# A change to a kernel

A Trainium2 kernel in Tile for eight cores. Each change is traced through the code before it is run; then its result is given, and at the end why.

## The inputs

From the reference program:

~~~python
kernel_name = 'mk_decoder_postln_d1_seqx_r8_0e14db'
~~~

The reference program's inputs, by name, type and shape, before any split over the cores:

~~~text
x: bfloat16 [32, 56, 128]
ctx_1024: bfloat16 [32, 1500, 128]
L0_attn_w_attn: bfloat16 [128, 384]
L0_attn_b_attn: bfloat16 [384]
L0_attn_w_proj: bfloat16 [128, 128]
L0_attn_b_proj: bfloat16 [128]
L0_xattn_wq: bfloat16 [128, 128]
L0_xattn_wk: bfloat16 [128, 128]
L0_xattn_wv: bfloat16 [128, 128]
L0_xattn_wo: bfloat16 [128, 128]
L0_xattn_rel_bias: bfloat16 [32, 16]
L0_ffn_w1_w: bfloat16 [512, 128]
L0_ffn_w1_s: bfloat16 [512]
L0_ffn_w2_w: bfloat16 [512, 128]
L0_ffn_w2_s: bfloat16 [512]
L0_ffn_h1_w: bfloat16 [512, 512]
L0_ffn_h1_s: bfloat16 [512]
L0_ffn_h2_w: bfloat16 [512, 512]
L0_ffn_h2_s: bfloat16 [512]
L0_ffn_w3_w: bfloat16 [128, 512]
L0_ffn_w3_s: bfloat16 [128]
~~~

## The kernel

This version passes the check below.

~~~python
import ml_dtypes
import numpy as np
import concourse.bass as bass
from concourse import mybir
BF = mybir.dt.bfloat16
F32 = mybir.dt.float32
I32 = mybir.dt.int32
ET = mybir.EngineType
ACTF = mybir.ActivationFunctionType
ALU = mybir.AluOpType
AX = mybir.AxisListType
NB, T, D, S, H = 4, 56, 128, 1500, 16
NT, P = 12, 125
EPS = 1e-5
CORES = ("core_a", "core_b", "hbm")
def input_shard_spec():
    spec = {
        "x": (CORES, None, None),
        "ctx_1024": (CORES, None, None),
    }
    for n in ("w1", "w2", "h1", "h2", "w3"):
        spec[f"L0_ffn_{n}_w"] = (CORES, None)
        spec[f"L0_ffn_{n}_s"] = (CORES,)
    return spec
def _bucket(rp):
    b = 16 if rp > 0 else 0
    a = abs(rp)
    if a < 8:
        return b + a
    return b + 7 + sum(a >= lim for lim in (8, 12, 16, 23, 32, 46, 64, 91))
def _consts():
    c = np.zeros((128, 362), np.float32)
    c[:, 0:128] = np.eye(128)
    for t in range(112):
        for s in range(112):
            if t // 56 != s // 56 or s > t:
                c[t, 128 + s] = -1e12
    for p in range(128):
        c[p, 240 + (p % 64) // 8] = 1.0
        c[p, 248 + (p // 8) % 2] = 1.0
    for k in range(56):
        c[k, 250 + 56 + k] = 1.0
    o = np.zeros((32, 305), np.float32)
    for k in range(305):
        o[_bucket(k - 55), k] = 1.0
    return c.astype(ml_dtypes.bfloat16), o.astype(ml_dtypes.bfloat16)
def _toep(td, j):
    a = td[:, :]
    return bass.AP(tensor=a.tensor, offset=a.offset + P * j, ap=[[1, P], [305, 16], [1, 56]])
def kernel(tc, ins, outs):
    nc = tc.nc
    c1, c2 = _consts()
    cblob = nc.inline_tensor(c1, name="kconsts")
    oblob = nc.inline_tensor(c2, name="konehot")
    with (
        tc.sbuf_pool(name="cst", bufs=1) as cp,
        tc.sbuf_pool(name="wk", bufs=3) as wp,
        tc.manual_schedule(engines={ET.PE, ET.Activation, ET.DVE}),
    ):
        _body(tc, ins, outs, cp, wp, cblob, oblob)
def _body(tc, ins, outs, cp, wp, cblob, oblob):
    nc = tc.nc
    pe, act, dve, pool, sp = nc.tensor, nc.scalar, nc.vector, nc.gpsimd, nc.sync
    x, ctx = ins["x"], ins["ctx_1024"]
    out = outs[0]
    def sb(shape, name, dt=BF):
        return cp.tile(shape, dt, name=name)
    def load(eng, shape, src, name, dt=BF):
        t = cp.tile(shape, dt, name=name)
        eng.dma_start(out=t[:], in_=src)
        return t
    xn = load(sp, [112, 2, 128], x[:, :, :].rearrange("(j i) t c -> (i t) j c", j=2), "xn")
    cst = load(act, [128, 362], cblob[:, :], "cst")
    brow = load(act, [1, 384], ins["L0_attn_b_attn"][:].unsqueeze(0), "brow")
    rel = sb([32, 2, 16], "rel")
    rtab = ins["L0_xattn_rel_bias"]
    batt = load(pool, [128, 1], ins["L0_attn_b_attn"][256:384].unsqueeze(1), "batt")
    wat = load(sp, [128, 384], ins["L0_attn_w_attn"][:, :], "wat")
    wpj = load(act, [128, 128], ins["L0_attn_w_proj"][:, :], "wpj")
    act.preload_act_table_set("natural_log_exp_and_others")
    bprj = load(pool, [1, 128], ins["L0_attn_b_proj"][:].unsqueeze(0), "bprj")
    pool.dma_start(out=rel[:, 0, :], in_=rtab[:, :])
    pool.dma_start(out=rel[:, 1, :], in_=rtab[31:32, :].to_broadcast([32, 16]))
    ident = cst[:, 0:128]
    id112 = cst[0:112, 0:112]
    mask = cst[0:112, 128:240]
    m8 = cst[:, 240:248]
    mpar = cst[:, 248:250]
    shid = cst[0:56, 250:362]
    ctxn = [sb([P, NT, 128], f"ctxn{b}") for b in range(NB)]
    ctxT = [sb([128, NT * P + 4], f"ctxT{b}") for b in range(NB)]
    kT = [sb([128, NT * P + 4], f"kT{b}") for b in range(NB)]
    vaug = [sb([128, NT, 8, 17], f"vaug{b}") for b in range(NB)]
    qbd = [sb([128, 8, 56], f"qbd{b}") for b in range(NB)]
    def load_ctx(b):
        sp.dma_start(out=ctxn[b][:, 0:2, :], in_=ctx[b, 0:250, :].rearrange("(j p) c -> p j c", p=P))
        sp.dma_start(out=ctxn[b][:, 2:12, :], in_=ctx[b, 250:1500, :].rearrange("(p j) c -> p j c", p=P))
    relx = sb([32, 16], "relx")
    tabr = sb([16, 305], "tabr")
    load_ctx(0)
    wkx = load(sp, [128, 128], ins["L0_xattn_wk"][:, :], "wkx")
    wqx = load(sp, [128, 128], ins["L0_xattn_wq"][:, :], "wqx")
    load_ctx(1)
    wvx = load(sp, [128, 128], ins["L0_xattn_wv"][:, :], "wvx")
    oneh = load(act, [32, 305], oblob[:, :], "oneh")
    w1n = load(sp, [64, 128], ins["L0_ffn_w1_w"][:, :], "w1n")
    w2n = load(sp, [64, 128], ins["L0_ffn_w2_w"][:, :], "w2n")
    h1n = load(sp, [64, 512], ins["L0_ffn_h1_w"][:, :], "h1n")
    h2n = load(sp, [64, 512], ins["L0_ffn_h2_w"][:, :], "h2n")
    w3n = load(sp, [16, 512], ins["L0_ffn_w3_w"][:, :], "w3n")
    load_ctx(2)
    won = load(sp, [128, 128], ins["L0_xattn_wo"][:, :], "won")
    load_ctx(3)
    scl = sb([64, 5], "scl")
    for k, nm in enumerate(("w1", "w2", "h1", "h2", "w3")):
        n = 16 if nm == "w3" else 64
        pool.dma_start(out=scl[0:n, k : k + 1], in_=ins[f"L0_ffn_{nm}_s"][:].unsqueeze(1))
    eps = sb([128, 1], "eps", F32)
    warm = sb([128, 128], "warm")
    dve.memset(warm[:], 0.0)
    dve.memset(eps[:], EPS)
    ones1 = sb([1, 112], "ones1")
    dve.memset(ones1[:], 1.0)
    pool.tensor_tensor(rel[:, 0, :], rel[:, 0, :], rel[:, 1, :], ALU.subtract)
    NW = 30
    wts = [sb([P, H, 64], f"wt{i}") for i in range(NW)]
    for b in range(NB):
        pool.memset(ctxT[b][:, NT * P :], 0.0)
        pool.memset(kT[b][:, NT * P :], 0.0)
    for b in range(NB):
        pool.memset(vaug[b][:, :, :, 16:17], 1.0)
    for i in range(NW):
        pool.memset(wts[i][:, :, 56:64], 1.0)
    sclf = sb([64, 5], "sclf", F32)
    pool.tensor_copy(sclf[:, 0:4], scl[:, 0:4])
    pool.tensor_copy(sclf[0:16, 4:5], scl[0:16, 4:5])
    for k, w in enumerate((w1n, w2n, h1n, h2n, w3n)):
        n = 16 if k == 4 else 64
        pool.tensor_scalar(w[:], w[:], sclf[0:n, k : k + 1], 1.0, ALU.mult, ALU.mult)
    wom = sb([128, 2, 128], "wom")
    mparf = sb([128, 2], "mparf", F32)
    pool.tensor_copy(mparf[:], mpar)
    for par in range(2):
        pool.tensor_scalar(wom[:, par, :], won[:], mparf[:, par : par + 1], 1.0, ALU.mult, ALU.mult)
    def wt(shape, name, dt=F32):
        return wp.tile(shape, dt, name=name, tag=name)
    def newton_ops(var, n, tag):
        v, y, a = [wt([112, 1], tag + c)[0:n] for c in "vya"]
        ops = [
            lambda: dve.tensor_scalar(v, var, EPS, None, ALU.add),
            lambda: dve.tensor_scalar(
                y.bitcast(I32), v.bitcast(I32), -0.5, float(0x5F3759DF), ALU.mult, ALU.add
            ),
        ]
        ops += [
            lambda: dve.tensor_tensor(a, y, y, ALU.mult),
            lambda: dve.scalar_tensor_tensor(a, a, -0.5, v, ALU.mult, ALU.mult),
            lambda: dve.scalar_tensor_tensor(y, a, 1.5, y, ALU.add, ALU.mult),
        ] * 2
        return y, ops
    def newton(var, n):
        y, ops = newton_ops(var, n, "nw")
        for f in ops:
            f()
        return y
    def newton_pool(var, n, mean):
        v, y, a = wt([112, 1], "pv_")[0:n], wt([112, 1], "py_")[0:n], wt([112, 1], "pa_")[0:n]
        pool.tensor_scalar(v, var, EPS, 1.0, ALU.add, ALU.mult)
        pool.tensor_scalar(y.bitcast(I32), v.bitcast(I32), -0.5, float(0x5F3759DF), ALU.mult, ALU.add)
        for _ in range(2):
            pool.tensor_tensor(a, y, y, ALU.mult)
            pool.tensor_tensor(a, a, v, ALU.mult)
            pool.tensor_scalar(a, a, -0.5, 1.5, ALU.mult, ALU.add)
            pool.tensor_tensor(y, y, a, ALU.mult)
        return y
    def ln_act(var, n):
        r = wt([112, 1], "lr")[0:n]
        act.activation(r, var, ACTF.Ln, bias=eps[0:n, :])
        act.activation(r, r, ACTF.Exp, scale=-0.5)
        return r
    def stats(src, n):
        st, mv = wt([112, 6], "st"), wt([112, 2], "mv")
        dve.bn_stats(st[0:n], src)
        dve.bn_aggr(mv[0:n], st[0:n])
        return mv
    chp = tc.psum_pool(name="ch", bufs=4)
    flp = tc.psum_pool(name="fl", bufs=4)
    ch_pool, fl_pool = chp.__enter__(), flp.__enter__()
    def ch(shape, dt=F32):
        return ch_pool.tile(shape, dt, name="ch", tag="ch")
    def fl(shape, dt=F32):
        return fl_pool.tile(shape, dt, name="fl", tag="fl")
    x1 = sb([112, 2, 128], "x1")
    x1T = sb([128, 2, 112], "x1T")
    xT = sb([128, 2, 112], "xT")
    rsd = 1.0 / float(np.sqrt(np.float32(128)))
    xb = sb([112, 2, 128], "xb", F32)
    vp = sb([112, 2, 128], "vp")
    wvp = sb([128, 128], "wvp")
    wvT = sb([128, 128], "wvT")
    bvb = sb([128, 112], "bvb")
    eb = sb([P, 2, H, 56], "eb")
    qTs = [sb([128, 112], f"qTs{j}") for j in range(2)]
    kTs = [sb([128, 112], f"kTs{j}") for j in range(2)]
    def x_transpose(j):
        tp = ch([128, 112], BF)
        pe.transpose(tp[:], xn[:, j, :], id112)
        dve.tensor_copy(xT[:, j, :], tp[:])
    def attn_qk(j, mk, on_act):
        if on_act:
            ps = [mk([128, 112])[:] for _ in range(2)]
        else:
            p2 = mk([128, 2, 112])
            ps = [p2[:, 0, :], p2[:, 1, :]]
        for k in range(2):
            pe.matmul(ps[k], lhsT=brow[0:1, k * 128 : k * 128 + 128], rhs=ones1[:], start=True, stop=False)
            pe.matmul(ps[k], lhsT=wat[:, k * 128 : k * 128 + 128], rhs=xT[:, j, :], start=False, stop=True)
        dve.tensor_scalar(qTs[j][:], ps[0], rsd, None, ALU.mult)
        (act.copy if on_act else dve.tensor_copy)(kTs[j][:], ps[1])
    nm = [sb([112, 1], f"nm{j}", F32) for j in range(2)]
    sm = [sb([112, 1], f"sm{j}", F32) for j in range(2)]
    rs = [sb([112, 1], f"rs{j}", F32) for j in range(2)]
    pex = [sb([112, 112], f"pex{j}") for j in range(2)]
    yv = [sb([112, 128], f"yv{j}", F32) for j in range(2)]
    def attn_soft(j, mk):
        sps = mk([112, 112])
        pe.matmul(sps[:], lhsT=id112, rhs=mask, start=True, stop=False)
        pe.matmul(sps[:], lhsT=qTs[j][:], rhs=kTs[j][:], start=False, stop=True)
        dve.tensor_reduce(nm[j][:], sps[:], AX.X, ALU.max, negate=True)
        return sps
    def attn_exp(j, sps):
        act.activation(pex[j][:], sps[:], ACTF.Exp, bias=nm[j][:], accum_out=sm[j][:])
    def attn_pT(j, mk):
        tp = mk([112, 112], BF)
        pe.transpose(tp[:], pex[j][:], id112)
        dve.reciprocal(rs[j][:], sm[j][:])
        pT = sb([112, 112], f"pT{j}")
        dve.tensor_copy(pT[:], tp[:])
        return pT
    def attn_av_mm(j, mk, pT):
        ps = mk([112, 128])
        pe.matmul(ps[:], lhsT=pT[:], rhs=vp[:, j, :], start=True, stop=True)
        return ps
    def attn_av_dve(j, ps):
        dve.scalar_tensor_tensor(yv[j][:], ps[:], rs[j][:], xb[:, j, :], ALU.mult, ALU.add)
        return stats(yv[j][:], 112)
    def attn_x1(j, mk, mv, r):
        dve.tensor_scalar(x1[:, j, :], yv[j][:], mv[:, 0:1], r, ALU.subtract, ALU.mult)
        tp = mk([128, 112], BF)
        pe.transpose(tp[:], x1[:, j, :], id112)
        dve.tensor_copy(x1T[:, j, :], tp[:])
    def ctx_tr(mk, b, r, e, n=4):
        tp = mk([128, 8, 128], BF)
        for i in range(n):
            pe.transpose(tp[:, i, 0:P], ctxn[b][:, r * 4 + i, :], ident[0:P, 0:P])
        e(ctxT[b][:, r * 4 * P : (r * 4 + n) * P].rearrange("p (i s) -> p i s", s=P), tp[:, 0:n, 0:P])
    def k_proj(mk, b, r, e):
        ps = mk([128, 512])
        pe.matmul(ps[:, 0:500], lhsT=wkx[:], rhs=ctxT[b][:, r * 500 : r * 500 + 500], start=True, stop=True)
        e(kT[b][:, r * 500 : r * 500 + 500], ps[:, 0:500])
    def v_proj(mk, b, r):
        ps = mk([128, 4, 128])
        for i in range(4):
            o = (r * 4 + i) * P
            pe.matmul(ps[:, i, :], lhsT=ctxT[b][:, o : o + 128], rhs=wvx[:], start=True, stop=True)
        dve.tensor_copy(vaug[b][:, r * 4 : r * 4 + 4, :, 0:16], ps[:].rearrange("p i (w e) -> p i w e", e=16))
    def q_proj(mk, b):
        ps = mk([128, 56])
        pe.matmul(ps[:], lhsT=wqx[:], rhs=x1T[:, b // 2, (b % 2) * 56 : (b % 2) * 56 + 56], start=True, stop=True)
        dve.tensor_tensor(
            qbd[b][:],
            ps[:].unsqueeze(1).to_broadcast([128, 8, 56]),
            m8.unsqueeze(2).to_broadcast([128, 8, 56]),
            ALU.mult,
        )
    wps = fl([128, 128])
    def warmup(n):
        for _ in range(n):
            pe.matmul(wps[:], lhsT=warm[:], rhs=warm[:], start=True, stop=True)
    warmup(25)
    x_transpose(0)
    dve.tensor_copy(bvb[:], batt[:].to_broadcast([128, 112]))
    warmup(3)
    attn_qk(0, ch, True)
    x_transpose(1)
    tp = fl([128, 128], BF)
    pe.transpose(tp[:], wat[:, 256:384], ident)
    act.copy(wvT[:], tp[:])
    warmup(3)
    sps = attn_soft(0, ch)
    ps = fl([128, 128])
    pe.matmul(ps[:], lhsT=wvT[:], rhs=wpj[:], start=True, stop=True)
    act.copy(wvp[:], ps[:])
    attn_exp(0, sps)
    ctx_tr(fl, 0, 2, dve.tensor_copy)
    ps = fl([112, 2, 128])
    for j in range(2):
        pe.matmul(ps[:, j, :], lhsT=xT[:, j, :], rhs=wvp[:], start=True, stop=True)
    act.copy(vp[:], ps[:])
    xp = ch([112, 2, 128])
    def xbias(j):
        pe.matmul(xp[:, j, :], lhsT=id112, rhs=xn[:, j, :], start=True, stop=False)
        pe.matmul(xp[:, j, :], lhsT=bvb[:], rhs=wpj[:], start=False, stop=False)
        pe.matmul(xp[:, j, :], lhsT=ones1[:], rhs=bprj[:], start=False, stop=True)
    xbias(0)
    pT = attn_pT(0, ch)
    xbias(1)
    act.copy(xb[:], xp[:])
    ctx_tr(fl, 0, 0, act.copy)
    ps_av = attn_av_mm(0, ch, pT)
    ctx_tr(fl, 0, 1, act.copy)
    mv = attn_av_dve(0, ps_av)
    r = ln_act(mv[:, 1:2], 112)
    k_proj(fl, 0, 0, act.copy)
    k_proj(fl, 0, 1, act.copy)
    act.activation(relx[:], rel[:, 0, :], ACTF.Exp)
    act.preload_act_table_set("exp_and_others")
    ctx_tr(fl, 1, 2, dve.tensor_copy)
    attn_x1(0, ch, mv, r)
    ctx_tr(fl, 1, 0, dve.tensor_copy)
    warmup(4)
    q_proj(ch, 0)
    ctx_tr(fl, 1, 1, dve.tensor_copy)
    k_proj(fl, 0, 2, dve.tensor_copy)
    warmup(5)
    flp.__exit__(None, None, None)
    chp.__exit__(None, None, None)
    mspm = tc.psum_pool(name="ms", bufs=2, reuse_waits="tile")
    scpm = tc.psum_pool(name="sc", bufs=3, reuse_waits="tile")
    msp, scp = mspm.__enter__(), scpm.__enter__()
    def ms(shape, dt=F32):
        return msp.tile(shape, dt, name="ms", tag="ms")
    wmine = sb([128, 704], "wmine")
    wall = sb([128, 11, 8, 64], "wall")
    def ffn_weights():
        tp = ms([128, 704], BF)
        pe.transpose(tp[:, 0:64], w1n[:], ident[0:64, 0:64])
        pe.transpose(tp[:, 64:128], w2n[:], ident[0:64, 0:64])
        for q, w in enumerate((h1n, h2n)):
            for k in range(4):
                o = 128 + q * 256 + k * 64
                pe.transpose(tp[:, o : o + 64], w[:, k * 128 : k * 128 + 128], ident[0:64, 0:64])
        for k in range(4):
            o = 640 + k * 16
            pe.transpose(tp[:, o : o + 16], w3n[:, k * 128 : k * 128 + 128], ident[0:16, 0:16])
        dve.tensor_copy(wmine[:], tp[:])
        with tc.collective(replica_groups=[list(range(8))], shared_outs=[wall[:]], sems=1) as cc:
            cc.remote_dma_broadcast_einops(
                wall[:],
                wmine[:].rearrange("p (k f) -> p k f", f=64),
                remote_sem=cc.sems[0],
                repeat="R p k f -> S p k R f",
            )
            cc.wait_inc(cc.sems[0], 16, acquire=[wall[:]])
    def W12(k, m):
        return wall[:, k, 2 * m : 2 * m + 2, :].rearrange("p r f -> p (r f)")
    def HW(q, k, m):
        return wall[:, 2 + q * 4 + k, 2 * m : 2 * m + 2, :].rearrange("p r f -> p (r f)")
    def W3(k):
        return wall[:, 10, :, k * 16 : k * 16 + 16]
    aT = sb([128, 2, 2, 56], "aT")
    aTu = sb([128, 2, 2, 56], "aTu")
    x2U = [sb([112, 128], "x2U0"), sb([56, 128], "x2U1"), sb([56, 128], "x2U2")]
    x2T = [sb([128, 112], "x2T0"), sb([128, 56], "x2T1"), sb([128, 56], "x2T2")]
    recs = sb([128, NB, 8], "recs", F32)
    pvt = {}
    def fin_norm(b):
        o = pvt.pop(b)
        an = sb([128, 8, 16], f"an{b}")
        dve.reciprocal(recs[:, b, :], o[:, :, 16])
        dve.tensor_tensor(an[:], o[:, :, 0:16], recs[:, b, :].unsqueeze(2).to_broadcast([128, 8, 16]), ALU.mult)
        return an
    def fin_tr(b, mk, an):
        tp = mk([128, 2, 64], BF)
        pe.transpose(tp[:].rearrange("p q t -> p (q t)"), an[:].rearrange("p w d -> p (w d)"), ident)
        dst = aTu[:, :, b, :] if b < 2 else aT[:, b - 2, :, :]
        dve.tensor_copy(dst, tp[:, :, 0:56])
    def finish(b, mk):
        fin_tr(b, mk, fin_norm(b))
    def unit_mm(u, mk):
        n = 112 if u == 0 else 56
        y2 = mk([n, 128])
        pe.matmul(
            y2[:],
            lhsT=id112 if u == 0 else ident[0:112, 56 * (u - 1) : 56 * (u - 1) + 56],
            rhs=x1[:, 0 if u == 0 else 1, :],
            start=True,
            stop=False,
        )
        for par in range(2):
            lhsT = aTu[:, par].rearrange("p b t -> p (b t)") if u == 0 else aT[:, u - 1, par, :]
            pe.matmul(y2[:], lhsT=lhsT, rhs=wom[:, par, :], start=False, stop=(par == 1))
        return y2
    def unit_tr(u, mk):
        n = 112 if u == 0 else 56
        tp = mk([128, n], BF)
        pe.transpose(tp[:], x2U[u][:], ident[0:n, 0:n])
        dve.tensor_copy(x2T[u][:], tp[:])
    ustate = {}
    def unit_a(u):
        n = 112 if u == 0 else 56
        y2 = unit_mm(u, ms)
        y2s = sb([n, 128], f"y2s{u}", F32)
        dve.tensor_copy(y2s[:], y2[:])
        mv = stats(y2s[:], n)
        ustate[u] = (y2s, mv, newton_pool(mv[0:n, 1:2], n, None))
    def unit_x(u):
        n = 112 if u == 0 else 56
        y2s, mv, r = ustate[u]
        dve.tensor_scalar(x2U[u][:], y2s[:], mv[0:n, 0:1], r, ALU.subtract, ALU.mult)
    hA1 = sb([128, 4, 112], "hA1")
    def early_w12(p):
        ps = ms([128, 2, 2, 112])
        for k in range(2):
            for m in range(2):
                pe.matmul(ps[:, k, m, :], lhsT=W12(k, 2 * p + m), rhs=x2T[0][:], start=True, stop=True)
        e = wt([128, 2, 112], "e")
        act.activation(e[:], ps[:, 0], ACTF.Tanh, scale=0.5)
        def a():
            dve.scalar_tensor_tensor(e[:], e[:], 1.0, ps[:, 0], ALU.add, ALU.mult)
        def b():
            dve.scalar_tensor_tensor(hA1[:, 2 * p : 2 * p + 2, :], e[:], 0.5, ps[:, 1], ALU.mult, ALU.mult)
        return a, b
    def scores(g, keep):
        b, i = divmod(g, NT)
        ps = [scp.tile([128, 2, 512], F32, name="sc", tag="sc") for _ in range(2)]
        for _ in range(keep):
            pe.matmul(ps[0][:, 0, 0:448], lhsT=ident, rhs=ctxT[0][:, 0:448], start=True, stop=True)
        for k in range(2):
            o = (i + k) * P
            for q in range(2):
                pe.matmul(
                    ps[k][:, q, 0:448],
                    lhsT=kT[b][64 * q : 64 * q + 64, o : o + 128],
                    rhs=qbd[b][64 * q : 64 * q + 64].rearrange("p h t -> p (h t)"),
                    start=True,
                    stop=True,
                )
        for k in range(2):
            act.activation(
                wts[(g + k) % NW][:, :, 0:56].rearrange("p (q h) t -> p q h t", q=2),
                ps[k][0:P, :, 0:448].rearrange("p q (h t) -> p q h t", t=56),
                ACTF.Exp,
            )
    def ebm(b, i):
        w = wts[(b * NT + i) % NW]
        pool.tensor_tensor(w[:, :, 0:56], w[:, :, 0:56], eb[:, i, :, ::-1], ALU.mult)
    def pv(g):
        b, i = divmod(g, NT)
        if i == 2:
            pvt[b] = ms([128, 8, 17])
        w = wts[g % NW]
        for k in range(8):
            pe.matmul(
                pvt[b][:, k, :],
                lhsT=w[:, 2 * k : 2 * k + 2, :].rearrange("p h t -> p (h t)"),
                rhs=vaug[b][0:P, i, k, :],
                start=(i == 2 and k == 0),
                stop=(i == (11 if b == 3 else 1)),
                skip_group_check=True,
            )
    st = {}
    def tab():
        tbp = ms([16, 305])
        pe.matmul(tbp[:], lhsT=relx[:], rhs=oneh[:], start=True, stop=True)
        dve.tensor_copy(tabr[:], tbp[:])
        td = nc.dram_tensor("toep", [16, 305], BF)
        sp.dma_start(out=td[:, :], in_=tabr[:])
        for j in range(2):
            sp.dma_start(out=eb[:, j], in_=_toep(td, j))
    def X2():
        attn_qk(1, ms, False)
    def X3():
        st["s"] = attn_soft(1, ms)
        attn_exp(1, st["s"])
    def X5():
        st["pT"] = attn_pT(1, ms)
    def X6():
        st["mv"] = attn_av_dve(1, attn_av_mm(1, ms, st["pT"]))
        st["r"] = newton_pool(st["mv"][:, 1:2], 112, None)
    def X7():
        attn_x1(1, ms, st["mv"], st["r"])
    def PVs(b, a, c):
        return [lambda g=b * NT + i: pv(g) for i in range(a, c)]
    def Tj(b):
        return [lambda: ctx_tr(ms, b, 0, dve.tensor_copy, 8), lambda: ctx_tr(ms, b, 2, dve.tensor_copy)]
    def Kj(b):
        return [lambda r=r: k_proj(ms, b, r, dve.tensor_copy) for r in range(3)]
    def Vj(b):
        return [lambda r=r: v_proj(ms, b, r) for r in range(3)]
    Qj = [lambda b=b: q_proj(ms, b) for b in range(NB)]
    EB = [[lambda b=b, i=i: ebm(b, i) for i in range(2)] for b in range(NB)]
    FN = [lambda b=b: st.__setitem__(("an", b), fin_norm(b)) for b in range(NB)]
    FT = [lambda b=b: fin_tr(b, ms, st[("an", b)]) for b in range(NB)]
    T1, T2, T3 = Tj(1), Tj(2), Tj(3)
    K1, K2, K3 = Kj(1), Kj(2), Kj(3)
    V0, V1, V2, V3 = Vj(0), Vj(1), Vj(2), Vj(3)
    def PVo(b, *ii):
        return [lambda g=b * NT + i, f=(b, i): pv(g) for i in ii]
    plan = [
        [K1[0], tab],
        [K1[1], X2],
        [K1[2], X3],
        [Qj[1], X5, V0[0]],
        [X6, V0[1], ffn_weights],
        [V0[2], T2[1]],
        [T2[0]] + PVo(0, 2, 3) + EB[0],
        [K2[0]] + PVo(0, 4, 5, 6),
        [K2[1]] + PVo(0, 7, 8, 9) + [X7],
        [K2[2]] + PVo(0, 10, 11, 0, 1),
        [FN[0], Qj[2], FT[0], V1[0]] + EB[1],
        [V1[1], T3[0], T3[1], V1[2]],
        [K3[0]] + PVo(1, 2, 3, 4),
        [K3[1]] + PVo(1, 5, 6, 7) + EB[2],
        [K3[2]] + PVo(1, 8, 9, 10),
        [V2[0]] + PVo(1, 11, 0, 1),
        [FN[1], Qj[3], FT[1], V2[1]],
        [lambda: unit_a(0), V2[2]] + PVo(2, 2, 3),
        [V3[0]] + PVo(2, 4, 5, 6, 7),
        [V3[1], lambda: unit_x(0)] + PVo(2, 8, 9, 10, 11) + EB[3],
        [lambda: unit_tr(0, ms)] + PVo(2, 0, 1) + [FN[2], V3[2]],
        PVo(3, 2, 3, 4, 5),
        [FT[2]] + PVo(3, 6, 7, 8),
        PVo(3, 9, 0, 1, 10),
    ]
    before = {21: lambda: [f() for f in early_w12(0)], 23: lambda: [f() for f in early_w12(1)]}
    for k, jobs in enumerate(plan):
        if k in before:
            before[k]()
        scores(2 * k, 1 if 0 < k < 4 else 0)
        for f in jobs:
            f()
    act.preload_act_table_set("gelu_and_others")
    hB1 = sb([128, 4, 112], "hB1")
    hC = [sb([128, 4, 112], "hC0"), sb([128, 4, 56], "hC1"), sb([128, 4, 56], "hC2")]
    def hid(mk, q, src, n, ms_=range(4), ps=None):
        ps = ps if ps is not None else mk([128, 4, n])
        for m in ms_:
            for k in range(4):
                pe.matmul(ps[:, m, :], lhsT=HW(q, k, m), rhs=src[:, k, :], start=(k == 0), stop=(k == 3))
        return ps
    y21 = unit_mm(1, ms)
    y2s1 = sb([56, 128], "y2s1", F32)
    dve.tensor_copy(y2s1[:], y21[:])
    for f in PVo(3, 11):
        f()
    st1, mv1 = sb([56, 6], "st1", F32), sb([56, 2], "mv1", F32)
    st2, mv2 = sb([56, 6], "st2", F32), sb([56, 2], "mv2", F32)
    r1, n1 = newton_ops(mv1[:, 1:2], 56, "nA")
    r2, n2 = newton_ops(mv2[:, 1:2], 56, "nB")
    o3 = pvt.pop(3)
    an3 = sb([128, 8, 16], "an3")
    dve.reciprocal(recs[:, 3, :], o3[:, :, 16])
    dve.bn_stats(st1[:], y2s1[:])
    dve.tensor_tensor(an3[:], o3[:, :, 0:16], recs[:, 3, :].unsqueeze(2).to_broadcast([128, 8, 16]), ALU.mult)
    dve.bn_aggr(mv1[:], st1[:])
    n1[0]()
    scpm.__exit__(None, None, None)
    tlp = tc.psum_pool(name="tl", bufs=6, reuse_waits="tile")
    tl_pool = tlp.__enter__()
    def tl(shape, dt=F32):
        return tl_pool.tile(shape, dt, name="tl", tag="tl")
    def w12(u):
        uv = [tl([128, 4, 56]) for _ in range(2)]
        for k in range(2):
            for m in range(4):
                pe.matmul(uv[k][:, m, :], lhsT=W12(k, m), rhs=x2T[u][:], start=True, stop=True)
        th = sb([128, 4, 56], f"th{u}", F32)
        act.activation(th[:], uv[0][:], ACTF.Tanh, scale=0.5)
        return uv, th
    def silu(u, uv, th):
        h = sb([128, 4, 56], f"hA_{u}")
        dve.scalar_tensor_tensor(th[:], th[:], 1.0, uv[0][:], ALU.add, ALU.mult)
        dve.scalar_tensor_tensor(h[:], th[:], 0.5, uv[1][:], ALU.mult, ALU.mult)
        return h
    def gelu(src, n, name):
        h = sb([128, 4, n], name)
        act.activation(h[:], src[:], ACTF.Gelu)
        return h
    def w3_out(u):
        n = 112 if u == 0 else 56
        y3 = tl([n, 128])
        pe.matmul(y3[:], lhsT=ident[0:n, 0:n], rhs=x2U[u][:], start=True, stop=False)
        for k in range(4):
            pe.matmul(y3[:], lhsT=hC[u][:, k, :], rhs=W3(k), start=False, stop=(k == 3))
        return y3
    fin = [sb([112, 128], "fin0"), sb([56, 128], "fin1"), sb([56, 128], "fin2")]
    every = [sb([112, 8, 128], "every0"), sb([56, 8, 128], "every1"), sb([56, 8, 128], "every2")]
    outv = out[:, :, :].rearrange("(r q) t c -> q t r c", q=4)
    outv2 = out[:, :, :].rearrange("(r j i) t c -> j (i t) r c", j=2, i=2)
    wz = tl([128, 512])
    def hot(n):
        for _ in range(n):
            pe.matmul(wz[:], lhsT=ident, rhs=ctxT[0][:, 0:512], start=True, stop=True)
    ps = hid(tl, 0, hA1, 112, range(3))
    fin_tr(3, tl, an3)
    hid(tl, 0, hA1, 112, range(3, 4), ps)
    act.activation(hB1[:], ps[:], ACTF.Gelu)
    for f in n1[1:5]:
        f()
    y2 = unit_mm(2, tl)
    dve.bn_stats(st2[:], y2[:])
    n1[5]()
    dve.bn_aggr(mv2[:], st2[:])
    n1[6]()
    n2[0]()
    n1[7]()
    n2[1]()
    dve.tensor_scalar(x2U[1][:], y2s1[:], mv1[:, 0:1], r1, ALU.subtract, ALU.mult)
    for f in n2[2:4]:
        f()
    ps0 = hid(tl, 1, hB1, 112)
    act.activation(hC[0][:], ps0[:], ACTF.Gelu)
    unit_tr(1, tl)
    for f in n2[4:]:
        f()
    uv1, th1 = w12(1)
    hot(2)
    dve.tensor_scalar(x2U[2][:], y2[:], mv2[0:56, 0:1], r2, ALU.subtract, ALU.mult)
    dve.scalar_tensor_tensor(th1[:], th1[:], 1.0, uv1[0][:], ALU.add, ALU.mult)
    y30 = w3_out(0)
    unit_tr(2, tl)
    hA_1 = sb([128, 4, 56], "hA_1")
    dve.scalar_tensor_tensor(hA_1[:], th1[:], 0.5, uv1[1][:], ALU.mult, ALU.mult)
    mv0 = stats(y30[:], 112)
    r0 = newton_pool(mv0[:, 1:2], 112, None)
    uv2, th2 = w12(2)
    hA_2 = silu(2, uv2, th2)
    ps = hid(tl, 0, hA_1, 56)
    hB_1 = gelu(ps, 56, "hB_1")
    hot(1)
    ps = hid(tl, 0, hA_2, 56)
    hB_2 = gelu(ps, 56, "hB_2")
    ps = hid(tl, 1, hB_1, 56)
    ps2 = hid(tl, 1, hB_2, 56)
    act.activation(hC[1][:], ps[:], ACTF.Gelu)
    act.activation(hC[2][:], ps2[:], ACTF.Gelu)
    y31 = w3_out(1)
    act.preload_act_table_set("natural_log_exp_and_others")
    mvf = sb([56, 2, 2], "mvf", F32)
    rf = sb([56, 2], "rf", F32)
    def stats_f(y, k):
        st6 = wt([112, 6], "st")
        dve.bn_stats(st6[0:56], y[:])
        dve.bn_aggr(mvf[:, k, :], st6[0:56])
    with tc.collective(replica_groups=[list(range(8))], shared_outs=[e[:] for e in every], sems=3) as cc:
        def send(u, y, m, r, dst):
            dve.tensor_scalar(fin[u][:], y[:], m, r, ALU.subtract, ALU.mult)
            cc.remote_dma_broadcast_einops(every[u][:], fin[u][:], remote_sem=cc.sems[u], repeat="R p f -> S p R f")
            cc.wait_inc(cc.sems[u], 16, acquire=[every[u][:]])
            sp.dma_start(out=dst, in_=every[u][:])
        send(0, y30, mv0[:, 0:1], r0, outv2[0])
        stats_f(y31, 0)
        y32 = w3_out(2)
        stats_f(y32, 1)
        act.activation(rf[:], mvf[:, :, 1], ACTF.Ln, bias=eps[0:56, :])
        act.activation(rf[:], rf[:], ACTF.Exp, scale=-0.5)
        send(1, y31, mvf[:, 0, 0:1], rf[:, 0:1], outv[2])
        send(2, y32, mvf[:, 1, 0:1], rf[:, 1:2], outv[3])
    tlp.__exit__(None, None, None)
    mspm.__exit__(None, None, None)
~~~

## The check

Each version is built for the chip and then run in the instruction-level simulator with its race detector on. The run must end, and the outputs must be finite and agree with the reference within bounds. A version can fail by a data race, a semaphore race, a deadlock, NaN or inf, wrong values, a read of memory that it has not written, or a refusal by the build. The simulator fills memory that was never written with NaN and refuses most reads of bytes that still belong to an earlier tile. Tile gives a tile its slot at its first write; tiles of one tag take their slots in the order in which the code first writes them, while other ready work may be reordered; a deadlock over slots is found when the kernel is built. The race detector takes semaphore waits and drains, with what follows from them, as order. Queue order serves between TensorE's matmuls and transposes, except in the row-tile case below; on another engine it does not order a compute instruction's write after an earlier compute instruction's read, whatever the distance. It also counts as data races, when nothing orders them, two engines on one PSUM bank and 32-partition quadrant, reads included; two matmuls from different row tiles of one tiling mode into one bank and quadrant; and two Pool instructions in which different Q7 cores both read or both write the same 16 partitions, the cores being counted from each operand's start partition. A wait on an engine's compute instruction covers its earlier compute instructions. Most reads of SBUF or PSUM bytes last written under another tensor's name are refused, padding included.

## Change 1, to the kernel above

~~~diff
--- before.py
+++ after.py
@@ -362,7 +362,10 @@
     aTu = sb([128, 2, 2, 56], "aTu")
     x2U = [sb([112, 128], "x2U0"), sb([56, 128], "x2U1"), sb([56, 128], "x2U2")]
     x2T = [sb([128, 112], "x2T0"), sb([128, 56], "x2T1"), sb([128, 56], "x2T2")]
-    recs = sb([128, NB, 8], "recs", F32)
+    chk = sb([128, 48], "chk", F32)
+    recs = chk[:, 0:32].rearrange("p (b k) -> p b k", k=8)
+    pool.memset(chk[:, 32:48], 1.0)
+    pool.tensor_copy(chk[0:32, 32:48], relx[:])
     pvt = {}
     def fin_norm(b):
         o = pvt.pop(b)
@@ -552,6 +555,10 @@
     an3 = sb([128, 8, 16], "an3")
     dve.reciprocal(recs[:, 3, :], o3[:, :, 16])
     dve.bn_stats(st1[:], y2s1[:])
+    rng = sb([128, 48], "rng", F32)
+    out_rng = sb([128, 48], "out_rng")
+    pool.tensor_scalar(rng[:], chk[:], 1e-30, 1e10, ALU.max, ALU.min)
+    pool.tensor_tensor(out_rng[:], rng[:], chk[:], ALU.subtract)
     dve.tensor_tensor(an3[:], o3[:, :, 0:16], recs[:, 3, :].unsqueeze(2).to_broadcast([128, 8, 16]), ALU.mult)
     dve.bn_aggr(mv1[:], st1[:])
     n1[0]()
@@ -592,12 +599,103 @@
     def hot(n):
         for _ in range(n):
             pe.matmul(wz[:], lhsT=ident, rhs=ctxT[0][:, 0:512], start=True, stop=True)
+    def exact_attention():
+        act.preload_act_table_set("exp_and_others")
+        tbp = tl([16, 305])
+        pe.matmul(tbp[:], lhsT=rel[:, 0, :], rhs=oneh[:], start=True, stop=True)
+        tbl = sb([16, 305], "tbl")
+        dve.tensor_copy(tbl[:], tbp[:])
+        td = nc.dram_tensor("toepl", [16, 305], BF)
+        sp.dma_start(out=td[:, :], in_=tbl[:])
+        lb = sb([P, 2, H, 56], "lb")
+        for j in range(2):
+            sp.dma_start(out=lb[:, j], in_=_toep(td, j))
+        mx = sb([128, 2, 8, 56], "mx", F32)
+        top = sb([128, 2, 8, 56], "top", F32)
+        sh = [sb([P, 2, 8, 56], f"sh{k}", F32) for k in range(2)]
+        pool.memset(mx[:], -1e30)
+        def logits(b, i, op, arg, dst):
+            o = i * P
+            for q in range(2):
+                ps = tl([128, 448])
+                pe.matmul(
+                    ps[:],
+                    lhsT=kT[b][64 * q : 64 * q + 64, o : o + 128],
+                    rhs=qbd[b][64 * q : 64 * q + 64].rearrange("p h t -> p (h t)"),
+                    start=True,
+                    stop=True,
+                )
+                src = ps[0:P].rearrange("p (h t) -> p h t", t=56)
+                if i < 2:
+                    dve.tensor_tensor(sh[i % 2][:, q], src, lb[:, i, 8 * q : 8 * q + 8, ::-1], ALU.add)
+                    src = sh[i % 2][:, q]
+                dve.tensor_tensor(dst[0:P, q], src, arg[0:P, q], op)
+        for b in range(NB):
+            if b:
+                dve.memset(mx[0:P], -1e30)
+            for i in range(NT):
+                logits(b, i, ALU.max, mx, mx)
+            pool.partition_all_reduce(
+                top[:].rearrange("p q h t -> p (q h t)"),
+                mx[:].rearrange("p q h t -> p (q h t)"),
+                128,
+                bass.bass_isa.ReduceOp.max,
+            )
+            o = tl([128, 8, 17])
+            for i in range(NT):
+                w = wts[i]
+                logits(b, i, ALU.subtract, top, sh[i % 2])
+                act.activation(w[:, :, 0:56].rearrange("p (q h) t -> p q h t", q=2), sh[i % 2][:], ACTF.Exp)
+                for k in range(8):
+                    pe.matmul(
+                        o[:, k, :],
+                        lhsT=w[:, 2 * k : 2 * k + 2, :].rearrange("p h t -> p (h t)"),
+                        rhs=vaug[b][0:P, i, k, :],
+                        start=(i == 0 and k == 0),
+                        stop=(i == 11),
+                        skip_group_check=True,
+                    )
+            rc = wt([128, 8], "rc")
+            dve.reciprocal(rc[:], o[:, :, 16])
+            an = wt([128, 8, 16], "anx", BF)
+            dve.tensor_tensor(an[:], o[:, :, 0:16], rc[:].unsqueeze(2).to_broadcast([128, 8, 16]), ALU.mult)
+            fin_tr(b, tl, an)
+        for u in range(3):
+            n = 112 if u == 0 else 56
+            y = unit_mm(u, tl)
+            mv = stats(y[:], n)
+            r = newton(mv[0:n, 1:2], n)
+            dve.tensor_scalar(x2U[u][:], y[:], mv[0:n, 0:1], r, ALU.subtract, ALU.mult)
+            if u < 2:
+                unit_tr(u, tl)
+        uv0 = [tl([128, 4, 112]) for _ in range(2)]
+        for k in range(2):
+            for m in range(4):
+                pe.matmul(uv0[k][:, m, :], lhsT=W12(k, m), rhs=x2T[0][:], start=True, stop=True)
+        th0 = wt([128, 4, 112], "th0")
+        act.activation(th0[:], uv0[0][:], ACTF.Tanh, scale=0.5)
+        dve.scalar_tensor_tensor(th0[:], th0[:], 1.0, uv0[0][:], ALU.add, ALU.mult)
+        dve.scalar_tensor_tensor(hA1[:], th0[:], 0.5, uv0[1][:], ALU.mult, ALU.mult)
+        for k in range(2):
+            for m in range(4):
+                pe.matmul(uv1[k][:, m, :], lhsT=W12(k, m), rhs=x2T[1][:], start=True, stop=True)
+        act.activation(th1[:], uv1[0][:], ACTF.Tanh, scale=0.5)
+        act.preload_act_table_set("gelu_and_others")
+        ps = hid(tl, 0, hA1, 112)
+        act.activation(hB1[:], ps[:], ACTF.Gelu)
+        ps = hid(tl, 1, hB1, 112)
+        act.activation(hC[0][:], ps[:], ACTF.Gelu)
     ps = hid(tl, 0, hA1, 112, range(3))
     fin_tr(3, tl, an3)
     hid(tl, 0, hA1, 112, range(3, 4), ps)
     act.activation(hB1[:], ps[:], ACTF.Gelu)
     for f in n1[1:5]:
         f()
+    cps = tl([1, 48])
+    pe.matmul(cps[:], lhsT=vaug[0][:, 0, 0, 16:17], rhs=out_rng[:], start=True, stop=True)
+    cjk = sb([1, 48], "cjk")
+    cnt = sb([1, 1], "cnt", F32)
+    act.activation(cjk[:], cps[:], ACTF.Copy, accum_out=cnt[:])
     y2 = unit_mm(2, tl)
     dve.bn_stats(st2[:], y2[:])
     n1[5]()
@@ -617,6 +715,9 @@
     uv1, th1 = w12(1)
     hot(2)
     dve.tensor_scalar(x2U[2][:], y2[:], mv2[0:56, 0:1], r2, ALU.subtract, ALU.mult)
+    unsafe = nc.values_load(cnt[:].bitcast(I32))
+    with tc.If(unsafe != 0, preferred_fallthrough_block=False):
+        exact_attention()
     dve.scalar_tensor_tensor(th1[:], th1[:], 1.0, uv1[0][:], ALU.add, ALU.mult)
     y30 = w3_out(0)
     unit_tr(2, tl)
~~~

### Trace

1. Hunks in order.
 (a) `recs` becomes an AP over columns 0:32 of fp32 `chk` [128,48]. Pool fills columns 32:48 with 1.0, then copies `relx` [32,16] into rows 0:32.
 (b) Pool forms `rng` and bf16 `out_rng` after the last `recs` write.
 (c) `exact_attention` is added. It uses `tl` banks, DRAM `toepl`, new SBUF tiles `tbl`, `lb`, `mx`, `top`, `sh0/1`, and tags `rc`, `anx`, `th0`, `nwv/nwy/nwa`.
 (d) A [1,48] matmul goes into tile `cps`, then a ScalarE Copy with `accum_out=cnt`.
 (e) `values_load` of `cnt` as int32 and `tc.If(unsafe != 0)` wrap the new function.

2. Hunk (a): are all 48 columns written under the name `chk` before `rng` reads them? Columns 0:32 are `(b k)` with k=8. `fin_norm(0)`, `(1)` and `(2)` write `recs[:, b, :]` as columns 0:8, 8:16 and 16:24, in plan rows 10, 16 and 20. `dve.reciprocal(recs[:, 3, :], ...)` writes 24:32 just before hunk (b). Columns 32:48 get the memset on 128 rows. No byte is left as NaN. The memset and the copy both start at partition 0, so rows 0:32 belong to Pool cores 0 and 1 in both. The write-after-write is on tracked tile bytes. `relx` was written by ScalarE in the first phase, before `tab()` reads it.

3. Are the reciprocals valid on all 128 rows? Row index is (head of pair)*64 + t. Rows with t in 56:64 use the weight padding, set by `pool.memset(wts[i][:, :, 56:64], 1.0)` for all 30 buffers. Their sum against the ones column is 12*125 = 1500, with reciprocal about 6.7e-4. Real rows sum exponentials of moderate logits. All are finite and far inside 1e-30..1e10.

4. Hunk (b): `tensor_scalar(rng, chk, 1e-30, 1e10, max, min)` returns each in-range fp32 value unchanged, so `rng - chk` is exactly +0 and its bf16 rounding is +0. `relx` is the exponential of a table difference, positive and moderate, also unchanged. Both inputs are SBUF, legal for Pool. VectorE reads `recs` for `an3` at the same time, which is read with read.

5. Hunk (d): `lhsT=vaug[0][:, 0, 0, 16:17]` is [128,1]. Are rows 125:128 written? The memset `vaug[b][:, :, :, 16:17]` covers 128 partitions, while `v_proj` writes only 0:16 of the last axis. The operands are both bf16, K=128, M=1, N=48, 192 bytes in one bank. `start=True` overwrites. Copy is an ordinary ScalarE function, which the Trainium skill's ScalarE LUT page says every table set carries, so the active gelu set serves. `cnt` is fp32 [1,1] and sums 48 zeros, giving bits 0. Its cast `cjk` is never read.

6. Does `cps` overfill tag `tl` (6 slots)? Order of first writes: hid ps, tp, cps, y2, ps0, unit_tr tp, uv1[0], uv1[1], wz. At `uv1[0]` the live set can be y2, ps0 and tp. The readers of hid ps (gelu), the first tp (VectorE copy) and cps (Copy) precede it and need nothing later from TensorE. With uv1[0], uv1[1] and wz taken as readers finish, at most six are held. The reader of y2 is the `x2U[2]` scale, whose inputs `mv2` and `r2` come from earlier VectorE work. No cycle.

7. Does the load of `cnt` close a loop across engines? The chain is VectorE reciprocal, Pool rng, Pool out_rng, TensorE cps, ScalarE Copy, all queued before the `If`. Pool has no earlier waiting work that depends on something after the `If`: `newton_pool(mv0)` comes later, and the first collective's data was already needed by `early_w12`. Every engine reaches the branch.

8. The branch is built even when not taken, so slots inside matter. Live across it are uv1[0], uv1[1] and wz (`hot(1)` comes later), leaving three `tl` banks. Trip b=0, i=0: each `logits` call takes one bank per q, read by VectorE, then free. With `o` held, two banks rotate. Middle trip b=2, i=6 is the same without `lb`. Last trip b=3, i=11 ends with `stop`, then rc and an read `o`, and `fin_tr` takes one. The unit loop holds y plus one transpose. `uv0` takes two, is read by VectorE, then `hid` takes one. Three suffice throughout.

9. Branch operand shapes: ps [128,448] fp32 is 1792 bytes; `src` [125,8,56] matches `lb[:, i, 8q:8q+8, ::-1]` and `sh[:, q]`. `uv0` is 4*112*4 = 1792 bytes. The row tiles q=0 and q=1 use separate tiles. `partition_all_reduce` works on SBUF `mx`, whose rows 125:128 hold -1e30 from the Pool memset, giving `top` on 128 rows. The Trainium skill does not say more about that call's signature. Pool touches no PSUM.

10. Names in the closure: `uv1` and `th1` are bound before the call; inner `ps`, `o`, `r`, `y` are local. After the branch, `th1`, `uv1`, `hC[0]`, `x2U` and `x2T` hold values written outside when it is skipped, so nothing read later depends on a skipped write. Both paths leave the gelu table set active.

11. SBUF space: the old kernel adds to roughly 170 KB (wts 61,440, the four context groups about 49 KB, wall 11,264, every 6,144). New: mx, top and lb 3,584 each, sh 7,168, th0 3*1,792, anx 768, tbl 640, small ones under 1 KB; about 25.5 KB. Near 196 KB against about 212,800 bytes, more than 5 KiB clear.

12. Weighing: the count is exactly zero, the exceptional path is skipped, and the original values flow on. The riskiest new access is the int32 load of `cnt` feeding the branch. It is closed by the tracked chain from `accum_out=cnt[:]` and by the exact +0 of `rng - chk`. Residual doubt lies in the builder's acceptance of the branch body. The forecast is that the check is passed.

Verdict before the run: it passes the check (chance of passing: 80 in 100).

### Result

The version deadlocked.

~~~text
concourse.bass_interp.DeadlockException: Deadlock detected!
Tile tl_1464 (needed by I-1462, BassTileConditionalBlock from kernel.py::719) is waiting for a slot of tag 'tl' (without tag= or offset=, a tile's tag is its name) of pool 'tl' (bufs=6); only 3 of that tag's slots are held (by tl_1370, tl_1440, tl_1441), but this control-flow block can't start until as many are free as its body uses.
If the tiles on a line above must be live at the same time, raise bufs= for their tag or give some of them another tag.
Core 0, ins I-2682, InstTensorScalarPtr from kernel.py::721 deadlocked waiting for instruction I-2644, InstActivation from kernel.py::682 to complete in instruction I-2682
Core 0, ins I-2682, InstTensorScalarPtr from kernel.py::721 deadlocked waiting for instruction I-2637, InstMatmult from kernel.py::681 to complete in instruction I-2682
Core 0, ins I-2682, InstTensorScalarPtr from kernel.py::721 deadlocked waiting for instruction I-2638, InstMatmult from kernel.py::681 to complete in instruction I-2682
Core 0, ins I-2682, InstTensorScalarPtr from kernel.py::721 deadlocked waiting for instruction I-1462, BassTileConditionalBlock from kernel.py::719 to start in instruction I-2682
Core 0, ins I-2684, InstMatmult from kernel.py::590 deadlocked waiting for instruction I-2575, InstTensorScalarPtr from kernel.py::668 to complete in instruction I-2684
Core 0, ins I-2684, InstMatmult from kernel.py::590 deadlocked waiting for instruction I-1462, BassTileConditionalBlock from kernel.py::719 to start in instruction I-2684
Core 0, ins I-2684, InstMatmult from kernel.py::590 deadlocked waiting for instruction I-2665, InstMatmult from kernel.py::543 to start in instruction I-2684
Core 0, ins I-2685, InstMatmult from kernels/til
~~~

## Trying a fix

The message says that the block from line 719, `tc.If(unsafe != 0, ...)`, cannot start: `tl` has 6 slots, three are held by tl_1370, tl_1440 and tl_1441, and the three left are fewer than its body uses. The holders are likely `wz`, `uv1[0]` and `uv1[1]`: all were written before the `If` and have uses after it. Step 8 counted the body's simultaneous need, but its many `tl` tiles can rotate over all six slots, and these must be available to it at entry. The later waits at 721 and 590 follow; the last line is cut. Calling `exact_attention` there set this off. The body needs slots that nothing holds across it. The two `ms` banks serve: `y21` and `o3` are read before, no later code takes `ms`, and `o` plus one `ps`, `y` plus a transpose, or the `uv0` pair fit in two.

~~~diff
--- before.py
+++ after.py
@@ -600,5 +600,5 @@
         for _ in range(n):
             pe.matmul(wz[:], lhsT=ident, rhs=ctxT[0][:, 0:512], start=True, stop=True)
-    def exact_attention():
+    def exact_attention(tl):
         act.preload_act_table_set("exp_and_others")
         tbp = tl([16, 305])
@@ -718,5 +718,5 @@
     unsafe = nc.values_load(cnt[:].bitcast(I32))
     with tc.If(unsafe != 0, preferred_fallthrough_block=False):
-        exact_attention()
+        exact_attention(ms)
     dve.scalar_tensor_tensor(th1[:], th1[:], 1.0, uv1[0][:], ALU.add, ALU.mult)
     y30 = w3_out(0)
~~~

The body then takes no slot of tag `tl`, so `wz` and `uv1` may stay held, and it uses at most the two `ms` slots, both free by then. Inside, `o` keeps one bank while the `logits` tiles take turns in the other; every tile fits 2 KiB. SBUF is unchanged. What remains is a fault hidden behind the deadlock, perhaps in the branch load or the tags `st` and `mv`, which have no earlier holder left. Passing is likely. Chance of passing: 77 in 100.

The patched version passed the check.

The pass confirms that, with the body's tiles in `ms`, the block can start while `wz` and `uv1` stay held. By step 4 the branch is skipped, so the pass says nothing of how its body runs or what it computes, and the patched version was not run on a chip. The patch cures the fault.

## Why change 1 failed

The rule comes from the message: a control-flow block needs every slot that its body uses of a tag to be available to it before it starts. With the order of its engines fixed by `manual_schedule`, as here, a tile that is used after the block cannot give up its slot to let the block in. Before the change the kernel had no `If`, so each `tl` tile took its slot at its own first write, as earlier readers finished.

On a chip. The build stops while the instructions are being ordered, so no program exists and nothing reaches a chip.

The trace in hindsight. Step 8 went wrong. It named the held tiles correctly, "uv1[0], uv1[1] and wz", and the number of banks left, three. It then walked the body in program order and concluded "Three suffice throughout". That assumed that the block may begin and then recycle slots as its readers finish. The block is scheduled as one unit, and its demand on a tag must be available to it before it starts.

The patched version shows that the body can be scheduled with the two slots of `ms`. Its least number of live tiles was therefore never the question. The printed code showed the danger: one tag of six served both the tiles held across the `If` and all of the body's many PSUM tiles, with nothing separating them.

Step 7 looked at the chain of `cnt` and at Pool's earlier work, but not at slots, so its conclusion, "Every engine reaches the branch", did not hold.

To carry over. When the body of a control-flow block, such as an `If`, allocates from a tag of which tiles that the body does not use are also held across the block, count those held tiles against the demand reserved for the whole body at its start, not against the fewest tiles live at one moment in program order.
